# A change to a kernel

A Trainium2 kernel in raw Bass. Each change is traced through the code before it is run; then its result is given, and at the end why.

## The inputs

From the reference program:

~~~python
kernel_name = 'mk_sandwich_d1_jaxref_r4_909d2b'
~~~

The reference program's inputs, by name, type and shape:

~~~text
L0_attn_x: float32 [8, 512, 256]
L0_attn_Wqkv: float32 [768, 256]
L0_attn_bqkv: float32 [768]
L0_attn_Wout: float32 [256, 256]
L0_attn_bout: float32 [256]
L0_attn_Wimp: float32 [1, 256]
L0_attn_bimp: float32 [1]
L0_attn_Walpha: float32 [16, 256]
L0_attn_balpha: float32 [16]
L0_attn_spike_threshold: float32 []
L0_attn_log_k: float32 [16]
L0_attn_qk_scale: float32 []
L0_ffn_Wr: float32 [8, 256]
L0_ffn_W1: float32 [8, 256, 1024]
L0_ffn_b1: float32 [8, 1024]
L0_ffn_Wo: float32 [1024, 256]
L0_ffn_bo: float32 [256]
L0_ffn_gamma: float32 [256]
L0_ffn_beta: float32 [256]
~~~

## The kernel

This version passes the check below. Parts that the changes do not touch are left out, as marked.

~~~python
import numpy as np
import concourse.bass as bass
from concourse import mybir
from contextlib import ExitStack
F32 = mybir.dt.float32
BF16 = mybir.dt.bfloat16
I32 = mybir.dt.int32
U32 = mybir.dt.uint32
ALU = mybir.AluOpType
ACT = mybir.ActivationFunctionType
AXX = mybir.AxisListType.X
P = 128
B, T, C = 8, 512, 256
H, D = 16, 16
E, FF = 8, 1024
NT = T // P
CC = C // P
FC = FF // P
TOK = B * T
TILES = TOK // P
HG = 4
G = H // HG
QKV = 3 * C
COLS = QKV + H + 1
NQK = 2 * H
SLOTS = TOK // P + E - 1
BG = 5
NB = 2 * BG
TURNS = -(-SLOTS // NB)
BLOCKS = TURNS * NB
CAPB = TOK // P + 1
ROW = 2 * C + 1
# ... lines 33 to 45 left out
    link(nc.vector.scalar_tensor_tensor(out=t, in0=v, scalar=-0.5, in1=out, op0=ALU.mult, op1=ALU.mult))
    link(nc.vector.tensor_tensor(t, t, out, ALU.mult))
    link(nc.vector.scalar_tensor_tensor(out=out, in0=t, scalar=1.5, in1=out, op0=ALU.add, op1=ALU.mult))
def inverse_sqrt(nc, link, out, v, t):
    inverse_sqrt_guess(nc, link, out, v, t)
    for _ in range(3):
# ... lines 52 to 63 left out
def sandwich_kernel(nc, x, w_all, b_all, wout_t, bout, thr, log_k, qk_scale, wr_t, w1, b1, wo, bo, gamma, beta, out):
    ctx = ExitStack()
    with ctx:
        def sb(name, shape, dt=F32):
            return ctx.enter_context(nc.sbuf_tensor(name, shape, dt))
        s_sent = ctx.enter_context(nc.semaphore("rows_sent"))
        s_pad = ctx.enter_context(nc.semaphore("empty_rows_sent"))
        s_out = ctx.enter_context(nc.semaphore("rows_out"))
        cleared = []
        def sem(name):
            s = ctx.enter_context(nc.semaphore(name))
            cleared.append(s.num)
            return s
        def clear_all():
            assert cleared == list(range(cleared[0], cleared[0] + len(cleared)))
            nc.all_engine_barrier(sems_to_clear=range(cleared[0], cleared[-1] + 1))
        def bc(ap, shape):
            return ap.broadcast_to(shape)
        PSH = ctx.enter_context(nc.psum_tensor("banks", [P, 8 * 512], F32))
        bank = [PSH[:, 512 * i:512 * (i + 1)] for i in range(8)]
        MB, EB, PTB = (0, 1), (2, 3), (4, 5)
        BA, BB = 6, 7
# ... lines 86 to 91 left out
        ball = sb("ball", [P, COLS])
# ... lines 93 to 103 left out
        iota_k = sb("iota_k", [P, BLOCKS])
        iota_cap = sb("iota_cap", [P, E])
        iota_p = sb("iota_p", [P, 1])
        pid_i = sb("pid_i", [P, 1], I32)
        cap_i = sb("cap_i", [P, E], I32)
        fill = sb("fill", [P, ROW])
        base = sb("base", [P, E])
        idcol = sb("idcol", [P, NT], I32)
        xs_d = nc.dram_tensor("xs_scratch", ((E * CAPB + 1) * P, ROW), F32, kind="Internal").ap()
        s_w = sem("weights_loaded")
# ... lines 114 to 116 left out
        s_dve = sem("dve_chain")
        s_pool = sem("pool_chain")
        s_x = sem("x_loaded")
# ... lines 120 to 124 left out
        s_qkv = sem("qkv_biased")
# ... lines 126 to 161 left out
        s_hT = sem("h_transposed")
        s_hTc = sem("hT_copied")
        s_lg = sem("router_logits_ready")
        s_oh = sem("onehot_ready")
# ... lines 166 to 171 stand in the diff
        s_up = sem("expert_up_ready")
# ... lines 173 to 185 stand in the diff
        x_sb = ab("x_sb", [P, NT, C])
        xnT = ab("xnT", [P, CC, T])
        xnT2 = ab("xnT2", [P, CC, T])
        st6 = ab("st6", [P, NT, 6])
# ... lines 190 to 193 left out
        qkv = ab("qkv", [P, NT, COLS])
# ... lines 195 to 223 left out
        mx8 = ab("mx8", [P, NT, 8])
        ix8 = ab("ix8", [P, NT, 8], U32)
        exf = ab("exf", [P, NT])
        onehot = ab("onehot", [P, NT, E])
# ... lines 228 to 237 stand in the diff
                    sp.dma_start(wrT[:, c, :], wr_t[c * P:(c + 1) * P, :]).then_inc(s_w, 16)
                sp.dma_start(ball[:, :], b_all.partition_broadcast(P)).then_inc(s_w, 16)
                sp.dma_start(boutB[:, :], bout.partition_broadcast(P)).then_inc(s_w, 16)
                sp.dma_start(thrB[:, :], thr.partition_broadcast(P)).then_inc(s_w, 16)
                sp.dma_start(logk[:, :], log_k.partition_broadcast(P)).then_inc(s_w, 16)
                sp.dma_start(qks[:, :], qk_scale.partition_broadcast(P)).then_inc(s_w, 16)
                sp.wait_ge(s_fillset, 1)
                sp.dma_start(xs_d[E * CAPB * P:(E * CAPB + 1) * P, :], fill[:, :]).then_inc(s_fill, 16)
                sp.wait_ge(s_w, NW)
                sp.wait_ge(s_fill, 16)
            @block.gpsimd
            def _(pool):
                n = [0]
                def link(ins):
                    n[0] += 1
                    ins.then_inc(s_pool, 1)
                    pool.wait_ge(s_pool, n[0])
                nc.gpsimd.memset(fill[:, 0:2 * C], 0.0)
                nc.gpsimd.memset(fill[:, 2 * C:ROW].bitcast(I32), TOK).then_inc(s_fillset, 1)
# ... lines 257 to 260 left out
                nc.gpsimd.affine_select(out=ident[:, :], in_=ident[:, :], compare_op=ALU.not_equal, fill=1.0,
                                        base=0, pattern=[[-1, P]], channel_multiplier=1)
                nc.gpsimd.affine_select(out=ident_bf[:, :], in_=ident_bf[:, :], compare_op=ALU.not_equal, fill=1.0,
                                        base=0, pattern=[[-1, P]], channel_multiplier=1)
                nc.gpsimd.affine_select(out=mask_bf[:, :], in_=mask_bf[:, :], compare_op=ALU.is_ge, fill=MASKED,
                                        base=0, pattern=[[-1, P]], channel_multiplier=1)
                nc.gpsimd.affine_select(out=lower[:, :], in_=ones[:, :], compare_op=ALU.is_gt, fill=0.0,
                                        base=0, pattern=[[1, P]], channel_multiplier=-1)
# ... lines 269 to 278 left out
            def _(act):
                nc.scalar.preload_act_table_set("natural_log_exp_and_others")
                act.wait_ge(s_w, NW)
                nc.scalar.activation(safe[:, :], qks[:, :], ACT.Exp, scale=-1.0).then_inc(s_act, 1)
                act.wait_ge(s_dve, 2)
                nc.scalar.activation(lk2[:, :], gcoef[:, :], ACT.Exp, scale=-1.0).then_inc(s_act, 1)
                act.wait_ge(s_act, 2)
                nc.scalar.activation(gcoef[:, :], lk2[:, :], ACT.Ln, bias=1.0).then_inc(s_act, 1)
            @block.vector
            def _(dve):
                n = [0]
                def link(ins):
                    n[0] += 1
                    ins.then_inc(s_dve, 1)
                    dve.wait_ge(s_dve, n[0])
                for t in (*tokE, *tokM):
                    nc.vector.memset(t[:, :, :, :], 0.0)
                for i in range(2):
                    nc.vector.memset(Qz[i][:, :, :], 0.0)
                for i in range(G):
                    last = nc.vector.memset(vaug[i][:, :, :, :], 0.0)
                link(last)
                for i in range(G):
                    nc.vector.memset(vaug[i][:, :, :, D:D + 1], 1.0)
                dve.wait_ge(s_w, NW)
                link(nc.vector.scalar_tensor_tensor(out=gcoef[:, :], in0=logk[:, :], scalar=-1.0, in1=logk[:, :],
                                                    op0=ALU.mult, op1=ALU.max))
                dve.wait_ge(s_act, 1)
                link(nc.vector.tensor_scalar(safe[:, :], safe[:, :], 1.0, None, ALU.add))
                link(nc.vector.reciprocal(safe[:, :], safe[:, :]))
                link(nc.vector.tensor_scalar(safe[:, :], safe[:, :], 1.5, None, ALU.mult))
                dve.wait_ge(s_act, 3)
                link(nc.vector.scalar_tensor_tensor(out=lk2[:, :], in0=logk[:, :], scalar=0.0, in1=gcoef[:, :],
                                                    op0=ALU.max, op1=ALU.add))
                link(nc.vector.tensor_scalar(lk2[:, :], lk2[:, :], 1e-6, None, ALU.add))
# ... lines 314 to 323 stand in the diff
        E_LAG = 4
        F_LAG = 4
        S_LAG = 5
        P_LAG = 6
        X_LAG = 7
        K_LAG = 8
        PREP_AT = {6: 1, 15: 2, 25: 3, 36: G}
        BUILD_AT = {0: 1, 3: 2, 7: 3, 33: G}
# ... lines 332 to 337 stand in the diff
            def done(u, lag):
                if u < 0 and not prev:
                    return 0
                return max(u + lag + 1, 0) if prev else u + 1
            def finished(g):
                return g + 1 + (1 if prev else 0)
            def unit_of(k):
                g, unit = UNITS[k % NU]
                return g, unit
# ... lines 347 to 353 stand in the diff
                @block.vector
                def _(dve):
                    n = [0]
                    def link(ins):
                        n[0] += 1
                        ins.then_inc(s_dve, 1)
                        dve.wait_ge(s_dve, n[0])
                    def row_stats(rows_of):
# ... lines 362 to 367 left out
                        nc.vector.tensor_scalar(vare[:, :], mv[:, :, 1], 1e-5, None, ALU.add).then_inc(s_var, 1)
# ... lines 369 to 371 left out
                    def normalise(dst_of, rows_of, signal):
                        for j in range(NT):
                            last = nc.vector.tensor_scalar(dst_of(j), rows_of(j), mv[:, j, 0:1], rstd[:, j:j + 1],
                                                           ALU.subtract, ALU.mult)
                        last.then_inc(signal, 1)
                    def distance(u):
                        if done(u, T_LAG) > 0:
                            dve.wait_ge(s_t, done(u, T_LAG))
                        nc.vector.scalar_tensor_tensor(out=cR[u % RC][:, :], in0=yR[u % RY][:, :], scalar=YMIN,
                                                       in1=cR[u % RC][:, :], op0=ALU.max, op1=ALU.mult).then_inc(s_f, 1)
# ... lines 382 to 391 left out
                    def keep_probsT(u):
# ... lines 393 to 397 left out
                        src = bank[PTB[u % 2]]
# ... lines 399 to 408 left out
                    def heads(g):
                        dve.wait_ge(s_ovT, finished(g))
                        if g == 0 and tail:
                            dve.wait_ge(s_yT, CC)
# ... lines 413 to 417 left out
                        dst = ytok[:, :, c:c + HG * D].rearrange("p t (h d) -> p t h d", h=HG)
                        nc.vector.tensor_tensor(dst, v[:, :, :, 0:D], bc(rs[:, :, :].unsqueeze(3), [P, NT, HG, D]),
                                                ALU.mult).then_inc(s_ytok, 1)
# ... lines 421 to 423 left out
                    def tail_bias():
                        dve.wait_ge(s_o, NT)
                        nc.vector.tensor_tensor(ob[:, :, :], PSH[:, 512 * BA:512 * (BA + 2)].rearrange(
                            "p (t c) -> p t c", t=NT), bc(boutB[:, :].unsqueeze(1), [P, NT, C]),
                            ALU.add).then_inc(s_or, 1)
# ... lines 429 to 454 left out
                    def tail_slots():
# ... lines 456 to 461 left out
                        link(nc.vector.tensor_tensor(base[:, :], run[:, NT - 1, :], tot[:, NT - 1, :], ALU.add))
                        link(nc.vector.tensor_tensor(run[:, :, :], run[:, :, :], rank, ALU.add))
                        link(nc.vector.tensor_tensor(run[:, :, :], run[:, :, :], onehot[:, :, :], ALU.mult))
                        link(nc.vector.reduce_sum(posf[:, :], run[:, :, :], AXX))
                        nc.vector.tensor_copy(pos[:, :], posf[:, :]).then_inc(s_pos, 1)
                        dve.wait_ge(s_id, 1)
# ... lines 468 to 474 stand in the diff
                        normalise(x_of, x_of, s_xn)
                    def head_bias(j):
                        dve.wait_ge(s_proj, j + 1)
# ... lines 478 to 485 stand in the diff
                        link(nc.vector.reciprocal(ez[:, :, :], ez[:, :, :]))
                        if units:
                            dve.wait_ge(s_ga, 1)
                        nc.vector.tensor_scalar(spike_next[:, :], ez[:, :, H], thrB[:, 0:1], None, ALU.is_gt)
                        nc.vector.tensor_tensor(ga_next[:, :, :], ez[:, :, 0:H],
                                                bc(gcoef[:, :].unsqueeze(1), [P, NT, H]), ALU.mult)
# ... lines 492 to 517 left out
                    def head_times():
                        link(nc.vector.tensor_tensor(t2, r, r, ALU.mult))
                        nc.vector.tensor_copy(ratio[:, :, 0:H], r[:, :, 0:H])
                        nc.vector.tensor_scalar(ratio[:, :, H:NQK], r[:, :, H:NQK], -1.0, None,
                                                ALU.mult).then_inc(s_ratio, 1)
                        link(nc.vector.tensor_tensor(t2, t2, sp2, ALU.mult))
                        nc.vector.tensor_scalar(t2, t2, 1.0, None, ALU.add).then_inc(s_tsq, 1)
                    def head_times2():
                        dve.wait_ge(s_tguess, 1)
                        inverse_sqrt_step(nc, link, i2, t2, z)
                        nc.vector.tensor_tensor(time_[:, :, :], t2, i2, ALU.mult).then_inc(s_stats, 1)
# ... lines 529 to 582 left out
                def _(act):
                    def copy_operands_qe(g):
# ... lines 585 to 593 left out
                        nc.scalar.copy(KE[i][:, :], bank[BB]).then_inc(s_evac, 1)
                    def copy_operands_m(g):
                        act.wait_ge(s_tokT, 3 * preps.index(g) + 3)
                        nc.scalar.copy(KM[g % 2][:, :], bank[BA]).then_inc(s_evac, 1)
# ... lines 598 to 620 left out
                    def copy_pv(g):
# ... lines 622 to 624 left out
                        nc.scalar.copy(ov[:, :], bank[BB]).then_inc(s_ov, 1)
                    def copy_transposed(dst, ready, done_):
                        for c in range(CC):
                            act.wait_ge(ready, c + 1)
                            nc.scalar.copy(dst[:, c, :], bank[BA + c]).then_inc(done_, 1)
                    n = [0]
                    def guess_inverse_sqrt(out, v, signal):
# ... lines 632 to 634 left out
                        nc.scalar.activation(out, out, ACT.Exp, scale=-0.5).then_inc(signal, 1)
# ... lines 636 to 680 left out
                def _(pool):
# ... lines 682 to 686 left out
                    def build_q(g):
                        hq = slice(g % G * HG, (g % G + 1) * HG)
                        q, dst = part(0, g), tokQ[g % 2]
# ... lines 690 to 697 left out
                    def build_k(g):
# ... lines 699 to 701 left out
                        nc.gpsimd.tensor_tensor(tokM[g % 2][:, :, :, D + 1:2 * D], kk[:, :, :, 1:D],
                                                bc(ratio[:, :, hk].unsqueeze(3), S1), ALU.mult).then_inc(s_tok, 1)
                    def build_v(g):
# ... lines 705 to 714 left out
                        nc.gpsimd.tensor_copy(vaug[g % G][:, :, :, 0:D], part(2 * C, g)).then_inc(s_v, 1)
                    def difference(u):
                        if done(u, W_LAG) > 0:
                            pool.wait_ge(s_b, done(u, W_LAG))
                        nc.gpsimd.tensor_tensor(cR[u % RC][:, :], yR[u % RY][:, :], cR[u % RC][:, :],
                                                ALU.subtract).then_inc(s_d, 1)
# ... lines 721 to 729 left out
                    for k in range(NU):
                        if units and k == T_LAG:
# ... lines 732 to 734 left out
                            nc.gpsimd.tensor_scalar(gaF[:, :, :], ga_next[:, :, :], FC0, 0.0, ALU.mult,
                                                    ALU.add).then_inc(s_ga, 1)
# ... lines 737 to 741 left out
                        if tail and k == 3:
                            nc.gpsimd.tensor_copy(xrow[:, :, 2 * C].bitcast(I32), idcol[:, :]).then_inc(s_id, 1)
                        if tail and k == 17:
                            pool.wait_ge(s_on, 1)
                            pool.wait_ge(s_xr, 16)
                            nc.gpsimd.tensor_tensor(xrow[:, :, 0:C], xrow[:, :, 0:C], ob[:, :, :],
                                                    ALU.add).then_inc(s_x1, 1)
                        if tail and k == 36:
                            pool.wait_ge(s_pos, 1)
                            pool.wait_ge(s_h, 1)
                            pool.wait_ge(s_id, 1)
                            for j in range(NT):
                                pool.indirect_dma_start(
                                    out=xs_d, out_offset=bass.IndirectOffsetOnAxis(ap=pos[:, j:j + 1], axis=0),
                                    in_=xrow[:, j, :], in_offset=None).then_inc(s_sent, 16)
# ... lines 757 to 763 left out
                def _(pe):
# ... lines 765 to 769 left out
                    def transpose_operands_qe(g):
# ... lines 771 to 774 left out
                        if g == 1 and head:
                            pe.wait_ge(s_xnT, CC)
                        if g == 2 and tail:
                            pe.wait_ge(s_or, 1)
                        if g in (3, G) and head:
                            pe.wait_ge(s_qkv, NT)
                        if g >= 3 and units:
                            pe.wait_ge(s_ytok, finished(g - 3))
                        if g == G and tail:
                            pe.wait_ge(s_pos, 1)
# ... lines 785 to 800 left out
                    def dots(u):
# ... lines 802 to 804 left out
                        for h, t, off, w in unit:
                            dst = bank[EB[u % 2]]
# ... lines 807 to 836 left out
                    def transpose_values(g):
# ... lines 838 to 840 left out
                        if g == 2 and tail:
                            pe.wait_ge(s_pos, 1)
# ... lines 843 to 846 left out
                    def transpose_rows(rows_of, signal):
                        for c in range(CC):
# ... lines 849 to 851 left out
                            last.then_inc(signal, 1)
                    def project_out():
                        pe.wait_ge(s_yTc, CC)
# ... lines 855 to 860 left out
                    def route():
                        pe.wait_ge(s_hTc, CC)
# ... lines 863 to 867 left out
                    def rank():
                        pe.wait_ge(s_oh, 1)
                        oh = onehot[:, :, :].rearrange("p i e -> p (i e)")
                        nc.tensor.matmul(bank[BA][:, 64:64 + NT * E], lower[:, :], oh, start=True, stop=True)
                        nc.tensor.matmul(bank[BA][:, 128:128 + NT * E], ones[:, :], oh, start=True,
                                         stop=True).then_inc(s_rank, 1)
                    def project(j):
# ... lines 875 to 883 stand in the diff
                        last.then_inc(s_proj, 1)
                    for k in range(NU):
                        if units:
# ... lines 887 to 926 left out
        turn(0, units=True, head=True, tail=False)
# ... lines 928 to 930 left out
        turn(B, units=False, head=False, tail=True)
        actx.close()
        woS = sb("woS", [P, FC, C])
        boB = sb("boB", [P, C])
        gaB = sb("gaB", [P, C])
        beB = sb("beB", [P, C])
        block_row = sb("block_row", [P, BLOCKS], I32)
        block_expert = sb("block_expert", [P, BLOCKS], I32)
        cnt = sb("cnt", [P, E])
        cnt_i = sb("cnt_i", [P, E], I32)
        nblk = sb("nblk", [P, E])
        ends = [sb(f"ends{i}", [P, E]) for i in range(2)]
        cmp = sb("cmp", [P, BLOCKS, E])
        ebf = sb("ebf", [P, BLOCKS])
# ... lines 945 to 999 stand in the diff
        out_v = out.rearrange("b t c -> (b t) c")
        hrow = [sb(f"hrow{i}", [P, C]) for i in range(RW)]
        xrows = [sb(f"xrows{i}", [P, C]) for i in range(NB)]
        xids = [sb(f"xids{i}", [P, 1]) for i in range(NB)]
        hb = [sb(f"hb{i}", [P, C]) for i in range(RW)]
# ... lines 1005 to 1008 left out
        acc = [sb(f"acc{i}", [P, BG, C]) for i in range(2)]
        res = [sb(f"res{i}", [P, BG, C]) for i in range(2)]
        ids = [sb(f"ids{i}", [P, BG], I32) for i in range(2)]
        e6 = sb("e6", [P, BG, 6])
        emv = sb("emv", [P, BG, 2])
        ers = sb("ers", [P, BG])
        eva = sb("eva", [P, BG])
        etm = sb("etm", [P, BG])
# ... lines 1017 to 1027 stand in the diff
                return max(u + lag + 1, 0) if prev else u + 1
            def group_at(k, after):
                for g in range(2):
                    at = NORM_AT[g] + after
                    if at == k and units or at == k + NB and prev:
                        return g
                return None
            def groups_done(g, after, here):
                at = NORM_AT[g] + after
                if at < NB <= NORM_AT[g] + here:
                    return 0
                steps = [NORM_AT[x] + after for x in range(2)]
                return sum(1 for x in steps if x % NB <= at % NB and (prev if x >= NB else units))
            with nc.Block() as block:
                @block.sync
                def _(sp):
                    def load_weights(u):
                        i = u % RW
                        if done(u - RW, UP_LAG) > 0:
                            sp.wait_ge(s_up, done(u - RW, UP_LAG))
                            sp.wait_ge(s_gelu, 2 * done(u - RW, UP_LAG))
                        e = sp.value_load(block_expert[0:1, bass.ds(it * NB + u, 1)], min_val=0, max_val=E - 1)
                        sp.dma_start(w1S[i][:, :, :], w1_v[bass.ds(e, 1)].rearrange("o p c f -> p (o c) f")
                                     ).then_inc(s_w1[i], 16)
                        with nc.allow_non_contiguous_dma("an expert's bias, a column per chunk"):
                            sp.dma_start(b1S[i][:, :], b1_v[bass.ds(e, 1)].rearrange("o p f -> p (o f)")
                                         ).then_inc(s_w1[i], 16)
                    def load_rows(u):
                        i = u % RW
                        if done(u - RW, ROWS_LAG) > 0:
                            sp.wait_ge(s_ehT, done(u - RW, ROWS_LAG))
                            sp.wait_ge(s_hb, done(u - RW, ROWS_LAG))
                        at = sp.value_load(block_row[0:1, bass.ds(it * NB + u, 1)], min_val=0, max_val=E * CAPB)
                        sp.dma_start(hrow[i][:, :], xs_v[bass.ds(at, 1), :, C:2 * C].rearrange("o p c -> p (o c)")
# ... lines 1062 to 1068 stand in the diff
                                     ).then_inc(s_rows[i], 16)
# ... lines 1070 to 1079 stand in the diff
                        for i in range(RW):
                            sp.wait_ge(s_hrow[i], 16 * (NB // RW))
                            sp.wait_ge(s_w1[i], 32 * (NB // RW))
                            sp.wait_ge(s_rows[i], 32)
                @block.vector
                def _(dve):
                    n = [0]
                    def link(ins):
# ... lines 1088 to 1094 stand in the diff
                        for j in range(BG):
                            last = nc.vector.bn_aggr(emv[:, j, :], e6[:, j, :])
                        link(last)
                        link(nc.vector.tensor_scalar(eva[:, :], emv[:, :, 1], eps, None, ALU.add))
                        inverse_sqrt(nc, link, ers[:, :], eva[:, :], etm[:, :])
# ... lines 1100 to 1130 stand in the diff
                        act.wait_ge(s_ehT, done(u, ROWS_LAG))
                        if done(u - 2, UP_LAG) > 0:
                            act.wait_ge(s_up, done(u - 2, UP_LAG))
                        nc.scalar.copy(hnT[u % 2][:, :, :],
                                       bank[6 + u % 2][:, 0:CC * P].rearrange("p (c q) -> p c q", c=CC)
                                       ).then_inc(s_ehTc, 1)
                    def gelu(u):
                        i = u % RW
                        act.wait_ge(s_up, done(u, UP_LAG))
                        if u >= 0:
                            act.wait_ge(s_w1[i], 32 * (u // RW + 1))
                        if done(u - 2, DOWN_LAG) > 0:
                            act.wait_ge(s_down, done(u - 2, DOWN_LAG))
                        for half in range(2):
                            for f in range(half * FC // 2, (half + 1) * FC // 2):
                                at = 1024 * (u % 2) + P * f
                                last = nc.scalar.activation(hid[u % 2][:, f, :], PSH[:, at:at + P], ACT.Gelu,
                                                            bias=b1S[i][:, f:f + 1])
                            last.then_inc(s_gelu, 1)
                    for k in range(NB):
                        if now(k, ROWS_LAG):
                            copy_hT(k - ROWS_LAG)
                        if now(k, UP_LAG):
                            gelu(k - UP_LAG)
                @block.tensor
                def _(pe):
                    def turn_rows(u):
                        if u >= 0:
                            pe.wait_ge(s_hrow[u % RW], 16 * (u // RW + 1))
                        if done(u - 2, ROWS_LAG) > 0:
                            pe.wait_ge(s_ehTc, done(u - 2, ROWS_LAG))
# ... lines 1162 to 1165 left out
                    def up(u):
                        i = u % RW
                        if done(u, ROWS_LAG) > 0:
                            pe.wait_ge(s_ehTc, done(u, ROWS_LAG))
# ... lines 1170 to 1179 left out
                    def down(u):
                        if done(u - 2, DOWN_LAG) > 0:
                            pe.wait_ge(s_sum, done(u - 2, DOWN_LAG))
                        if done(u, UP_LAG) > 0:
                            pe.wait_ge(s_gelu, 2 * done(u, UP_LAG))
                        for f in range(FC):
# ... lines 1186 to 1191 stand in the diff
                        if now(k, ROWS_LAG):
                            turn_rows(k - ROWS_LAG)
                        if now(k, DOWN_LAG):
# ... lines 1195 to 1205 stand in the diff
                        if done(u - RW, DOWN_LAG) > 0:
# ... lines 1207 to 1244 stand in the diff
            expert_turn(it, units=True, prev=True)
        expert_turn(TURNS, units=False, prev=True)
def kernel(**inputs):
    import numpy as _np
# ... lines 1249 to 1281 left out
~~~

## The check

Each version is built for the chip and then run in the instruction-level simulator with its race detector on. The run must end, and the outputs must be finite and agree with the reference within bounds. A version can fail by a data race, a semaphore race, a deadlock, NaN or inf, wrong values, a read of memory that it has not written, or a refusal by the build. The simulator fills memory that was never written with NaN and refuses most reads of bytes that still belong to an earlier tile. The race detector takes semaphore waits and drains, with what follows from them, as order. Queue order serves between TensorE's matmuls and transposes, except in the row-tile case below; on another engine it does not order a compute instruction's write after an earlier compute instruction's read, whatever the distance. It also counts as data races, when nothing orders them, two engines on one PSUM bank and 32-partition quadrant, reads included; two matmuls from different row tiles of one tiling mode into one bank and quadrant; and two Pool instructions in which different Q7 cores both read or both write the same 16 partitions, the cores being counted from each operand's start partition. A wait on an engine's compute instruction covers its earlier compute instructions. Most reads of SBUF or PSUM bytes last written under another tensor's name are refused, padding included.

## Change 1, to the kernel above

~~~diff
--- before.py
+++ after.py
@@ -166,6 +166,7 @@
         s_rank = sem("ranks_ready")
         s_pos = sem("slots_ready")
         s_id = sem("numbers_ready")
+        s_tab = sem("block_table_ready")
         s_hb = sem("expert_h_biased")
         s_ehT = sem("expert_h_transposed")
         s_ehTc = sem("expert_hT_copied")
@@ -173,13 +174,14 @@
         s_gelu = sem("gelu_ready")
         s_down = sem("expert_down_ready")
         s_sum = sem("down_read")
-        s_n1 = sem("first_norm_ready")
-        s_gb = sem("gamma_beta_ready")
-        s_n2 = sem("second_norm_ready")
         s_res = sem("expert_rows_ready")
         s_hrow = [sem(f"expert_h_loaded_{i}") for i in range(RW)]
         s_rows = [sem(f"rows_loaded_{i}") for i in range(NB)]
         s_w1 = [sem(f"expert_loaded_{i}") for i in range(RW)]
+        x_v = x.rearrange("b (t p) c -> b p t c", p=P)
+        def batch_of(b):
+            one = x_v[b:b + 1] if isinstance(b, int) else x_v[bass.ds(b, 1)]
+            return one.rearrange("o p t c -> p (o t) c")
         actx = ExitStack()
         def ab(name, shape, dt=F32):
             return actx.enter_context(nc.sbuf_tensor(name, shape, dt))
@@ -228,10 +230,11 @@
         run = ab("run", [P, NT, E])
         posf = ab("posf", [P, NT])
         pos = ab("pos", [P, NT], I32)
-        NW = 16 * (3 * CC + 5)
+        NW = 16 * (3 * CC + 6)
         with nc.Block() as block:
             @block.sync
             def _(sp):
+                sp.dma_start(x_sb[:, :, :], batch_of(0)).then_inc(s_w, 16)
                 for c in range(CC):
                     sp.dma_start(wall[:, c, :], w_all[c * P:(c + 1) * P, :]).then_inc(s_w, 16)
                     sp.dma_start(woutT[:, c, :], wout_t[c * P:(c + 1) * P, :]).then_inc(s_w, 16)
@@ -314,10 +317,6 @@
                 link(nc.vector.reciprocal(lk2[:, :], lk2[:, :]))
                 link(nc.vector.tensor_scalar(gcoef[:, :], lk2[:, :], -FSCALE, None, ALU.mult))
         clear_all()
-        x_v = x.rearrange("b (t p) c -> b p t c", p=P)
-        def batch_of(b):
-            one = x_v[b:b + 1] if isinstance(b, int) else x_v[bass.ds(b, 1)]
-            return one.rearrange("o p t c -> p (o t) c")
         W_LAG = 1
         D_LAG = 2
         T_LAG = 3
@@ -332,6 +331,7 @@
         def turn(b, units, head, tail):
             preps = (list(range(1, G)) if units else []) + ([G] if head else [])
             prev = tail
+            proj_bank = [BA if units else 2 * ((j + NT - 1) % NT) for j in range(NT)]
             HEAD_NORM, TAIL_NORM, TAIL_NORM2 = 1, 1 + head, 2 + head
             def now(k, lag):
                 return units if k >= lag else prev
@@ -347,7 +347,7 @@
             with nc.Block() as block:
                 @block.sync
                 def _(sp):
-                    if head:
+                    if head and units:
                         sp.dma_start(x_sb[:, :, :], batch_of(b + 1)).then_inc(s_x, 16)
                     if tail:
                         sp.dma_start(xrow[:, :, 0:C], batch_of(b - 1)).then_inc(s_xr, 16)
@@ -468,7 +468,8 @@
                         nc.vector.tensor_scalar(idcol[:, :], idcol[:, :], float(T), None, ALU.add)
                     x_of = lambda j: x_sb[:, j, :]
                     def head_stats():
-                        dve.wait_ge(s_x, 16)
+                        if units:
+                            dve.wait_ge(s_x, 16)
                         row_stats(x_of)
                     def head_norm():
                         row_scale(HEAD_NORM)
@@ -478,8 +479,8 @@
                         if units and j == 0:
                             dve.wait_ge(s_tok, 6 * (G - 1))
                             dve.wait_ge(s_v, G - 1)
-                        nc.vector.tensor_tensor(qkv[:, j, :], PSH[:, 512 * BA:512 * BA + COLS], ball[:, :],
-                                                ALU.add).then_inc(s_qkv, 1)
+                        nc.vector.tensor_tensor(qkv[:, j, :], PSH[:, 512 * proj_bank[j]:512 * proj_bank[j] + COLS],
+                                                ball[:, :], ALU.add).then_inc(s_qkv, 1)
                     def head_gates():
                         dve.wait_ge(s_ez, 1)
                         link(nc.vector.tensor_scalar(ez[:, :, :], ez[:, :, :], 1.0, None, ALU.add))
@@ -875,9 +876,9 @@
                         pe.wait_ge(s_xnT, CC)
                         if j == 0 and units:
                             pe.wait_ge(s_ytok, finished(0))
-                        if j >= 1:
+                        if j >= 1 and units:
                             pe.wait_ge(s_qkv, j)
-                        for dst, c0, c1 in ((BA, 0, 512), (BB, 512, COLS)):
+                        for dst, c0, c1 in ((proj_bank[j], 0, 512), (proj_bank[j] + 1, 512, COLS)):
                             for c in range(CC):
                                 last = nc.tensor.matmul(bank[dst][:, 0:c1 - c0], xnT[:, c, j * P:(j + 1) * P],
                                                         wall[:, c, c0:c1], start=(c == 0), stop=(c == CC - 1))
@@ -945,55 +946,6 @@
         stf = sb("stf", [P, BLOCKS])
         pad_f = sb("pad_f", [P, E])
         pad_i = sb("pad_i", [P, E], I32)
-        with nc.Block() as block:
-            @block.sync
-            def _(sp):
-                sp.dma_start(woS[:, :, :], wo.rearrange("(f p) c -> p f c", p=P)).then_inc(s_w, 16)
-                for dst, src in ((boB, bo), (gaB, gamma), (beB, beta)):
-                    sp.dma_start(dst[:, :], src.partition_broadcast(P)).then_inc(s_w, 16)
-                sp.wait_ge(s_w, 64)
-            @block.vector
-            def _(dve):
-                n = [0]
-                def link(ins):
-                    n[0] += 1
-                    ins.then_inc(s_dve, 1)
-                    dve.wait_ge(s_dve, n[0])
-                link(nc.vector.tensor_scalar(pad_f[:, :], base[:, :], iota_p[:, 0:1], None, ALU.add))
-                nc.vector.tensor_copy(pad_i[:, :], pad_f[:, :]).then_inc(s_pos, 1)
-                link(nc.vector.scalar_tensor_tensor(out=cnt[:, :], in0=base[:, :], scalar=float(P - 1),
-                                                    in1=iota_cap[:, :], op0=ALU.add, op1=ALU.subtract))
-                link(nc.vector.tensor_copy(cnt_i[:, :], cnt[:, :]))
-                link(nc.vector.tensor_scalar(cnt_i[:, :], cnt_i[:, :], 7, None, ALU.logical_shift_right))
-                link(nc.vector.tensor_copy(nblk[:, :], cnt_i[:, :]))
-                link(nc.vector.tensor_copy(ends[0][:, :], nblk[:, :]))
-                a, z, s = 0, 1, 1
-                while s < E:
-                    nc.vector.tensor_copy(ends[z][:, 0:s], ends[a][:, 0:s])
-                    link(nc.vector.tensor_tensor(ends[z][:, s:E], ends[a][:, s:E], ends[a][:, 0:E - s], ALU.add))
-                    a, z, s = z, a, 2 * s
-                link(nc.vector.tensor_tensor(cmp[:, :, :], bc(ends[a][:, :].unsqueeze(1), [P, BLOCKS, E]),
-                                             bc(iota_k[:, :].unsqueeze(2), [P, BLOCKS, E]), ALU.is_le))
-                link(nc.vector.reduce_sum(ebf[:, :], cmp[:, :, :], AXX))
-                link(nc.vector.tensor_tensor(cmp[:, :, :], cmp[:, :, :],
-                                             bc(nblk[:, :].unsqueeze(1), [P, BLOCKS, E]), ALU.mult))
-                link(nc.vector.reduce_sum(stf[:, :], cmp[:, :, :], AXX))
-                link(nc.vector.tensor_tensor(stf[:, :], iota_k[:, :], stf[:, :], ALU.subtract))
-                link(nc.vector.scalar_tensor_tensor(out=stf[:, :], in0=ebf[:, :], scalar=float(E), in1=stf[:, :],
-                                                    op0=ALU.is_lt, op1=ALU.mult))
-                link(nc.vector.scalar_tensor_tensor(out=stf[:, :], in0=ebf[:, :], scalar=float(CAPB), in1=stf[:, :],
-                                                    op0=ALU.mult, op1=ALU.add))
-                nc.vector.tensor_copy(block_row[:, :], stf[:, :])
-                link(nc.vector.tensor_scalar(ebf[:, :], ebf[:, :], float(E - 1), None, ALU.min))
-                link(nc.vector.tensor_copy(block_expert[:, :], ebf[:, :]))
-            @block.gpsimd
-            def _(pool):
-                pool.wait_ge(s_pos, 1)
-                for e in range(E):
-                    pool.indirect_dma_start(out=xs_d, out_offset=bass.IndirectOffsetOnAxis(ap=pad_i[:, e:e + 1], axis=0),
-                                            in_=fill[:, :], in_offset=None).then_inc(s_pad, 16)
-                pool.wait_ge(s_pad, 16 * E)
-        clear_all()
         w1_v = w1.rearrange("e (c p) f -> e p c f", p=P)
         b1_v = b1.rearrange("e (f p) -> e p f", p=P)
         xs_v = xs_d.rearrange("(k p) c -> k p c", p=P)
@@ -1017,11 +969,12 @@
         ROWS_LAG = 2
         UP_LAG = 3
         DOWN_LAG = 4
-        RES_LAG = BG
+        RES_LAG = 3
         NORM_AT = (BG - 1 + DOWN_LAG, NB - 1 + DOWN_LAG)
         def expert_turn(it, units, prev):
+            spare = 0 if units else BLOCKS - SLOTS
             def now(k, lag):
-                return units if k >= lag else prev
+                return units if k >= lag else prev and k - lag < -spare
             def done(u, lag):
                 if u < 0 and not prev:
                     return 0
@@ -1062,7 +1015,7 @@
                                      ).then_inc(s_hrow[i], 16)
                     def load_residual(u):
                         i = u % NB
-                        if u >= 0 and prev:
+                        if u >= BG and prev:
                             sp.wait_ge(s_res, 1)
                         at = sp.value_load(block_row[0:1, bass.ds(it * NB + u, 1)], min_val=0, max_val=E * CAPB)
                         sp.dma_start(xrows[i][:, :], xs_v[bass.ds(at, 1), :, 0:C].rearrange("o p c -> p (o c)")
@@ -1070,10 +1023,17 @@
                         with nc.allow_non_contiguous_dma("a number per row"):
                             sp.dma_start(xids[i][:, :], xs_v[bass.ds(at, 1), :, 2 * C:ROW].rearrange("o p c -> p (o c)")
                                          ).then_inc(s_rows[i], 16)
+                    if not prev:
+                        sp.dma_start(woS[:, :, :], wo.rearrange("(f p) c -> p f c", p=P)).then_inc(s_w, 16)
+                        for dst, src in ((boB, bo), (gaB, gamma), (beB, beta)):
+                            sp.dma_start(dst[:, :], src.partition_broadcast(P)).then_inc(s_w, 16)
+                        sp.wait_ge(s_tab, 1)
                     for k in range(NB):
                         if units:
+                            load_weights(k)
+                            if not prev and k == 0:
+                                sp.wait_ge(s_pad, 16 * E)
                             load_rows(k)
-                            load_weights(k)
                         if now(k, RES_LAG):
                             load_residual(k - RES_LAG)
                     if units:
@@ -1088,7 +1048,35 @@
                         n[0] += 1
                         ins.then_inc(s_dve, 1)
                         dve.wait_ge(s_dve, n[0])
-                    def normalise(a, eps, signal):
+                    def block_table():
+                        link(nc.vector.tensor_scalar(pad_f[:, :], base[:, :], iota_p[:, 0:1], None, ALU.add))
+                        nc.vector.tensor_copy(pad_i[:, :], pad_f[:, :]).then_inc(s_pos, 1)
+                        link(nc.vector.scalar_tensor_tensor(out=cnt[:, :], in0=base[:, :], scalar=float(P - 1),
+                                                            in1=iota_cap[:, :], op0=ALU.add, op1=ALU.subtract))
+                        link(nc.vector.tensor_copy(cnt_i[:, :], cnt[:, :]))
+                        link(nc.vector.tensor_scalar(cnt_i[:, :], cnt_i[:, :], 7, None, ALU.logical_shift_right))
+                        link(nc.vector.tensor_copy(nblk[:, :], cnt_i[:, :]))
+                        link(nc.vector.tensor_copy(ends[0][:, :], nblk[:, :]))
+                        a, z, s = 0, 1, 1
+                        while s < E:
+                            nc.vector.tensor_copy(ends[z][:, 0:s], ends[a][:, 0:s])
+                            link(nc.vector.tensor_tensor(ends[z][:, s:E], ends[a][:, s:E], ends[a][:, 0:E - s], ALU.add))
+                            a, z, s = z, a, 2 * s
+                        link(nc.vector.tensor_tensor(cmp[:, :, :], bc(ends[a][:, :].unsqueeze(1), [P, BLOCKS, E]),
+                                                     bc(iota_k[:, :].unsqueeze(2), [P, BLOCKS, E]), ALU.is_le))
+                        link(nc.vector.reduce_sum(ebf[:, :], cmp[:, :, :], AXX))
+                        link(nc.vector.tensor_tensor(cmp[:, :, :], cmp[:, :, :],
+                                                     bc(nblk[:, :].unsqueeze(1), [P, BLOCKS, E]), ALU.mult))
+                        link(nc.vector.reduce_sum(stf[:, :], cmp[:, :, :], AXX))
+                        link(nc.vector.tensor_tensor(stf[:, :], iota_k[:, :], stf[:, :], ALU.subtract))
+                        link(nc.vector.scalar_tensor_tensor(out=stf[:, :], in0=ebf[:, :], scalar=float(E), in1=stf[:, :],
+                                                            op0=ALU.is_lt, op1=ALU.mult))
+                        link(nc.vector.scalar_tensor_tensor(out=stf[:, :], in0=ebf[:, :], scalar=float(CAPB), in1=stf[:, :],
+                                                            op0=ALU.mult, op1=ALU.add))
+                        nc.vector.tensor_copy(block_row[:, :], stf[:, :])
+                        link(nc.vector.tensor_scalar(ebf[:, :], ebf[:, :], float(E - 1), None, ALU.min))
+                        nc.vector.tensor_copy(block_expert[:, :], ebf[:, :]).then_inc(s_tab, 1)
+                    def normalise(a, eps):
                         for j in range(BG):
                             last = nc.vector.bn_stats(e6[:, j, :], a[:, j, :])
                         link(last)
@@ -1100,31 +1088,44 @@
                         for j in range(BG):
                             last = nc.vector.tensor_scalar(a[:, j, :], a[:, j, :], emv[:, j, 0:1], ers[:, j:j + 1],
                                                            ALU.subtract, ALU.mult)
-                        last.then_inc(signal, 1)
+                        link(last)
                     def add_down(u):
                         g, j = u % NB // BG, u % BG
                         dve.wait_ge(s_down, done(u, DOWN_LAG))
                         if done(u, ROWS_LAG) > 0:
                             dve.wait_ge(s_hb, done(u, ROWS_LAG))
-                        if u >= 0 and j == 0 and prev:
-                            dve.wait_ge(s_res, g + 1)
+                        if u >= 0 and j == 0 and g == 1 and prev:
+                            dve.wait_ge(s_res, 1)
                         nc.vector.tensor_tensor(acc[g][:, j, :], bank[4 + u % 2][:, 0:C], hb[u % RW][:, :],
                                                 ALU.add).then_inc(s_sum, 1)
                     def first_norm(g):
-                        u = (g + 1) * BG - 1
-                        dve.wait_ge(s_sum, done(u if NORM_AT[g] < NB else u - NB, DOWN_LAG))
-                        normalise(acc[g], 1e-12, s_n1)
+                        u = (g + 1) * BG - 1 if NORM_AT[g] < NB else -1 - spare
+                        dve.wait_ge(s_sum, done(u, DOWN_LAG))
+                        a = acc[g][:, :, :]
+                        normalise(acc[g], 1e-12)
+                        link(nc.vector.tensor_tensor(a, a, bc(gaB[:, :].unsqueeze(1), [P, BG, C]), ALU.mult))
+                        link(nc.vector.tensor_tensor(a, a, bc(beB[:, :].unsqueeze(1), [P, BG, C]), ALU.add))
                     def second_norm(g):
-                        if groups_done(g, 2, 3) > 0:
-                            dve.wait_ge(s_gb, groups_done(g, 2, 3))
-                        normalise(acc[g], 1e-5, s_n2)
+                        normalise(acc[g], 1e-5)
+                        blocks = range(BG - (spare if g == 1 else 0))
+                        for j in blocks:
+                            i = g * BG + j
+                            if g == 0 or i - NB + RES_LAG >= 0:
+                                dve.wait_ge(s_rows[i], 32)
+                            nc.vector.tensor_tensor(res[g][:, j, :], acc[g][:, j, :], xrows[i][:, :], ALU.add)
+                        for j in blocks:
+                            last = nc.vector.tensor_copy(ids[g][:, j:j + 1], xids[g * BG + j][:, :].bitcast(I32))
+                        last.then_inc(s_res, 1)
+                    if not prev:
+                        block_table()
+                        dve.wait_ge(s_w, 64)
                     for k in range(NB):
                         if now(k, DOWN_LAG):
                             add_down(k - DOWN_LAG)
                         if group_at(k, 0) is not None:
                             first_norm(group_at(k, 0))
-                        if group_at(k, 3) is not None:
-                            second_norm(group_at(k, 3))
+                        if group_at(k, 1) is not None:
+                            second_norm(group_at(k, 1))
                 @block.scalar
                 def _(act):
                     def copy_hT(u):
@@ -1186,6 +1187,8 @@
                             last = nc.tensor.matmul(bank[4 + u % 2][:, 0:C], hid[u % 2][:, f, :], woS[:, f, :],
                                                     start=(f == 0), stop=(f == FC - 1))
                         last.then_inc(s_down, 1)
+                    if not prev:
+                        pe.wait_ge(s_w, 64)
                     for k in range(NB):
                         if now(k, UP_LAG):
                             up(k - UP_LAG)
@@ -1195,11 +1198,6 @@
                             down(k - DOWN_LAG)
                 @block.gpsimd
                 def _(pool):
-                    n = [0]
-                    def link(ins):
-                        n[0] += 1
-                        ins.then_inc(s_pool, 1)
-                        pool.wait_ge(s_pool, n[0])
                     def add_bias(u):
                         if u >= 0:
                             pool.wait_ge(s_hrow[u % RW], 16 * (u // RW + 1))
@@ -1207,38 +1205,28 @@
                             pool.wait_ge(s_sum, done(u - RW, DOWN_LAG))
                         nc.gpsimd.tensor_tensor(hb[u % RW][:, :], hrow[u % RW][:, :], boB[:, :],
                                                 ALU.add).then_inc(s_hb, 1)
-                    def gamma_beta(g):
-                        a = acc[g][:, :, :]
-                        if groups_done(g, 0, 2) > 0:
-                            pool.wait_ge(s_n1, groups_done(g, 0, 2))
-                        link(nc.gpsimd.tensor_tensor(a, a, bc(gaB[:, :].unsqueeze(1), [P, BG, C]), ALU.mult))
-                        nc.gpsimd.tensor_tensor(a, a, bc(beB[:, :].unsqueeze(1), [P, BG, C]), ALU.add).then_inc(s_gb, 1)
                     def send(g):
-                        if groups_done(g, 3, 4) > 0:
-                            pool.wait_ge(s_n2, groups_done(g, 3, 4))
-                        for i in range(g * BG, (g + 1) * BG):
-                            if NORM_AT[g] - NB + 4 >= RES_LAG:
-                                pool.wait_ge(s_rows[i], 32)
-                        for j in range(BG):
-                            nc.gpsimd.tensor_tensor(res[g][:, j, :], acc[g][:, j, :], xrows[g * BG + j][:, :], ALU.add)
-                        for j in range(BG):
-                            last = nc.gpsimd.tensor_copy(ids[g][:, j:j + 1], xids[g * BG + j][:, :].bitcast(I32))
-                        last.then_inc(s_res, 1)
-                        pool.wait_ge(s_res, groups_done(g, 4, 4))
-                        for j in range(BG):
+                        if groups_done(g, 1, 2) > 0:
+                            pool.wait_ge(s_res, groups_done(g, 1, 2))
+                        for j in range(BG - (spare if g == 1 else 0)):
                             pool.indirect_dma_start(
                                 out=out_v, out_offset=bass.IndirectOffsetOnAxis(ap=ids[g][:, j:j + 1], axis=0),
                                 in_=res[g][:, j, :], in_offset=None, bounds_check=TOK - 1,
                                 oob_is_err=False).then_inc(s_out, 16)
+                    if not prev:
+                        pool.wait_ge(s_pos, 1)
+                        for e in range(E):
+                            pool.indirect_dma_start(
+                                out=xs_d, out_offset=bass.IndirectOffsetOnAxis(ap=pad_i[:, e:e + 1], axis=0),
+                                in_=fill[:, :], in_offset=None).then_inc(s_pad, 16)
+                        pool.wait_ge(s_w, 64)
                     for k in range(NB):
-                        if group_at(k, 4) is not None:
-                            send(group_at(k, 4))
+                        if group_at(k, 2) is not None:
+                            send(group_at(k, 2))
                         if now(k, ROWS_LAG):
                             add_bias(k - ROWS_LAG)
-                        if group_at(k, 2) is not None:
-                            gamma_beta(group_at(k, 2))
                     if prev:
-                        pool.wait_ge(s_out, it * (16 * NB))
+                        pool.wait_ge(s_out, it * (16 * NB) - 16 * spare)
             clear_all()
         expert_turn(0, units=True, prev=False)
         with nc.Fori(1, TURNS) as it:
~~~

### Trace

1. The diff, hunk by hunk:
 - Semaphores: `s_tab` added; `s_n1`, `s_gb`, `s_n2` removed; `x_v` and `batch_of` moved up.
 - Prologue: x_sb is loaded for batch 0 on `s_w`, and NW grows by 16.
 - `turn`: `proj_bank`; the x load and its `s_x` wait only with `units`; `project` and `head_bias` use the new banks.
 - The block-table Block and its clear are removed. Table, constants and padding DMAs move into `expert_turn` with `not prev`.
 - `RES_LAG` goes from 5 to 3; `spare` is added; the `s_res` wait in `load_residual` starts at u >= BG.
 - gamma/beta and the residual add move from Pool to DVE; `send` becomes only the scatter, one step later than `second_norm`.

2. Constants. TOK = 4096, SLOTS = 32+8-1 = 39, NB = 10, TURNS = 4, BLOCKS = 40, so spare = 1 in the last turn. CC = 2, so NW = 16*12. The old 11 DMAs plus one x DMA make 12. The wait by `act.wait_ge(s_w, NW)` and its peers fits.

3. Without units, proj_bank is 2*((j+3)%4): 6, 0, 2, 4. Does dropping the `s_qkv` wait let PE hit a bank that DVE reads? Each j has its own pair (6,7), (0,1), (2,3), (4,5), and `head_bias(j)` reads 512*proj_bank[j] after `s_proj >= j+1`. COLS = 785 spans the pair. Pair 6,7 also took the transposes, but `pe.wait_ge(s_xnT, CC)` stands before project. Prep G waits `s_qkv, NT`. With units the bank is BA and the wait remains. This closes.

4. Is x_sb ready in the head-only turn? DVE skips `s_x`, but the prologue SP waits `s_w, NW` and clear_all has a barrier. The calls in lines 928 to 930 are left out. The printed turn(0, units=True, ...) loads batch b+1 with its own `s_x` wait.

5. Block table in turn 0. SP reads block_expert and block_row by value_load after `sp.wait_ge(s_tab, 1)`. The increment sits on the last copy, and a wait covers the earlier block_row copy. Pool reads pad_i after `s_pos >= 1`. SP waits `s_pad, 16 * E` before load_rows(0), hence before any read of xs_d. DVE, PE and Pool wait `s_w, 64` before gaB, woS and boB. No cycle: DVE needs only base and constants for the table; the sends of padding need only pad_i. Closed.

6. Steps of the expert turn. NORM_AT = (8, 13). first_norm: g0 at k=8, g1 at k=3 of the next turn. second_norm: g0 at k=9, g1 at k=4 of the next turn. send: at = 10 and 15, so g0 at k=0 and g1 at k=5, both of the next turn. groups_done(0,1,2): 9 < 10 <= 10 gives 0, so the barrier carries order. groups_done(1,1,2): steps 9 and 14, and only 14%10 = 4 is <= 4, so 1. DVE increments `s_res` to 1 at k=4, which Pool waits for at k=5. Closed.

7. Who waits for the residual rows? With RES_LAG = 3 the loads in a turn are u = -3..-1 (prev) at k=0..2 and u = 0..6 at k=3..9. Rows 7, 8, 9 therefore arrive in the next turn, and rows 5, 6 now arrive in their own turn at k=8, 9. `second_norm(0)` waits `s_rows[i], 32` for i = 0..4. `second_norm(1)` waits only if i-NB+RES_LAG = i-7 >= 0, so i = 7, 8, 9. Rows 5 and 6 are left to the end-of-turn wait on SP.

8. That wait is unchanged: `for i in range(RW): ... sp.wait_ge(s_rows[i], 32)`. RW's definition is left out, but the old code bounds it. Slots u % RW for negative u need RW to divide 10. RW = 10 would have hung the old turn 0, since rows 5..9 got no load there. So RW <= 5, and the wait reaches at most row 4. Rows 5 and 6 are covered by no wait on their own semaphores anywhere.
 Does the later `s_hrow` wait order them? The Trainium skill, on DMA, says completion is not FIFO per issuing engine and that the same queue does not order two DMAs; the order is the completion semaphore. load_residual(6) is even issued last. So in turn 1 at k=4 DVE reads xrows[5] and xrows[6] in `nc.vector.tensor_tensor(res[g][:, j, :], acc[g][:, j, :], xrows[i][:, :], ALU.add)`, and xids of both, with no wait on `s_rows[5]` or `s_rows[6]` after the DMA writes of turn 0. This is likely a data race.

9. Is it a semaphore race first? clear_all clears `s_rows[5]` and `s_rows[6]`, the latter with increments possibly in flight. Yet no instruction waits on those two any more, so there is no wait for an increment or clear to disturb. That weakens the semaphore reading, though the clear does come earlier in time.

10. Is res[0] free when rewritten? Before, Pool wrote res[0] and scattered it in the same turn, and the turn ended with `pool.wait_ge(s_out, ...)`. Now, in turn 1, Pool issues the scatter of res[0] and ids[0] at k=0, and DVE writes res[0] and ids[0] at k=9 of the same turn. The only `s_out` wait is on Pool at the turn's end. DVE's waits before that write are on `s_dve`, `s_down`, `s_hb`, `s_sum`, `s_rows` and `s_res`. `s_hb` comes from Pool tensor_tensor after the scatter was issued, but issue does not complete the DMA's read. An unordered pair follows: a DMA read of res[0] against a DVE write.
 For res[1] the write is at k=4, the scatter at k=5 and the wait at the end, so that pair closes.

11. Remaining places. load_residual u = 5, 6 waits `s_res >= 1`, after DVE's reads at k=4: closed. u = 0..4 overwrite rows read at k=9 of the previous turn: the barrier closes it. acc[1] at u = 5 waits `s_res, 1`. acc[0] is last read at k=9 by the same turn's final DVE work, and that turn ends in the barrier.
 Last turn: spare = 1. add_down takes u < -1, giving blocks to 38; `second_norm(1)` uses 4 blocks, and SP loads u = -3 and -2. The `s_out` count is 4*160-16 = 624 = 39*16. This agrees.
 Operands: the new DVE ops are all SBUF, fp32, with a bitcast copy to I32. They are legal.

12. Ranking. Both suspected faults lie in turn 1: the reads of xrows[5], xrows[6] at k=4, then the rewrite of res[0], ids[0] at k=9 against the scatter from k=0. Each is an access pair on SBUF with no wait on the DMA's own semaphore between. The forecast is a data race, with a clear of `s_rows[5]`/`s_rows[6]` as the lesser alternative.

Verdict before the run: it fails with a data race (chance of passing: 4 in 100).

### Result

The version failed with a semaphore race.

~~~text
SemaphoreRace: Pool (I-7864) clears semaphore 179:rows_loaded_6 from 32 to 0 but is not ordered after these increments of it, which may then land after it:
  SP (I-7283) (incremented it to 16)
  SP (I-7288) (incremented it to 32)
~~~

## Trying a fix

Step 8 found it: no wait covers `s_rows[6]` (`rows_loaded_6`, semaphore 179). Pool's clear I-7864 takes it from 32 to 0, unordered after SP's DMAs I-7283 and I-7288. `s_rows[5]` has no wait of its own either. The second edit mends step 10's unordered rewrite of `res[0]`.

~~~diff
--- before.py
+++ after.py
@@ -1041,4 +1041,5 @@
                             sp.wait_ge(s_hrow[i], 16 * (NB // RW))
                             sp.wait_ge(s_w1[i], 32 * (NB // RW))
+                        for i in range(NB - RES_LAG):
                             sp.wait_ge(s_rows[i], 32)
                 @block.vector
@@ -1207,4 +1208,6 @@
                                                 ALU.add).then_inc(s_hb, 1)
                     def send(g):
+                        if g == 1:
+                            pool.wait_ge(s_out, it * (16 * NB) - 16 * BG)
                         if groups_done(g, 1, 2) > 0:
                             pool.wait_ge(s_res, groups_done(g, 1, 2))
~~~

SP now waits for rows 0 to 6, all that a turn with units loads itself. Pool waits for group 0's 80 increments before group 1's scatter adds any; DVE's `s_hb` wait of 8 at k=9 then orders the rewrite of `res[0]` and `ids[0]`. The last turn's count is 560, which fits. The remaining risk is a fault the early stop hid, or one in left-out lines. Chance of passing: 85 in 100.

The patched version passed the check.

The run confirms that the two edits together pass; neither was run alone, and nothing was run on a chip. The first supplies the missing waits and cures the fault. A turn with units and `prev` also loads slots 7 to 9, so "all that a turn with units loads itself" is false; DVE waits for those. The second gives up overlap: from k = 5 Pool holds its later work until group 0's scatters land.

## Why change 1 failed

A clear must come after every earlier increment of its semaphore, as the message requires. Before the change SP's loop protected slots 0 to 4 (RW's line is left out, but since that version passed and no other wait covers slot 4, RW must be 5), and Pool's `pool.wait_ge(s_rows[i], 32)` in `send` the rest. A chip is exposed too: the ordering that the Trainium skill on DMA gives an author is the completion semaphore, and in the last turn `second_norm(1)` reads `xrows[6]` without it.

The trace in hindsight. Steps 7 and 8 found the gap; step 9 misjudged it: "no instruction waits on those two any more, so there is no wait for an increment or clear to disturb". It assumed that a clear matters only beside a wait. The clear is itself an access that must follow the increments, and the printed `clear_all()` ends every turn. Step 12 then ranked the reads at k = 4 of turn 1 first, although the clear of turn 0 precedes them.

Step 10's second fault holds by the code, but the failing run stopped without showing it. In the patched version Pool waits on `s_out` before group 1's scatter at k = 5, hence before the `add_bias` that makes the eighth `s_hb` increment, and DVE waits for 8 before it rewrites `res[0]`. No run tested that fault alone.

To carry over. When a lag changes which DMAs are issued within a turn that ends in a semaphore clear, recount the slots covered by waits before that clear. A DMA's increment that nothing orders before the clear races with it, even if nobody waits on that semaphore later.
